# A change to a kernel

A Trainium2 kernel in raw Bass. Each change is traced through the code before it is run; then its result is given, and at the end why.

## The inputs

The reference program's inputs, by name, type and shape:

~~~text
x: float32 [8, 128, 256]
ctx_2048: float32 [8, 128, 256]
mask_Bx1x2048_fk1: float32 [8, 1, 256]
L0_xattn_Wq: float32 [128, 128]
L0_xattn_bq: float32 [128]
L0_xattn_Wk: float32 [128, 128]
L0_xattn_bk: float32 [128]
L0_xattn_Wv: float32 [128, 128]
L0_xattn_bv: float32 [128]
L0_ffn_w_gate: float32 [1024, 256]
L0_ffn_w_up: float32 [1024, 256]
L0_ffn_w_down: float32 [256, 1024]
~~~

## The kernel

This version passes the check below. Parts that the changes do not touch are left out, as marked.

~~~python
from contextlib import ExitStack
import concourse.bass as bass
from concourse import mybir
F32 = mybir.dt.float32
BF16 = mybir.dt.bfloat16
FP8 = mybir.dt.float8e4
I32 = mybir.dt.int32
ALU = mybir.AluOpType
ACT = mybir.ActivationFunctionType
X_AXIS = mybir.AxisListType.X
LN_EPS = 1e-5
NEG = 1000000.0
EXPONENT_BITS = 0x7F800000
ONE_EXPONENT = 1 << 23
def bass_xattn_mx_ffn(nc, x, ctx_in, mask, wq, bq, wk, bk, wv, bv, w_gate, w_up, w_down, out):
    B, C, T = x.shape
    S = ctx_in.shape[2]
    F = w_gate.shape[0]
    HEADS = 16
# ... lines 20 to 23 left out
    PC = 2 * T
# ... lines 25 to 27 left out
    MXB = 32
# ... lines 29 to 37 left out
    FILL = ROWS - MASK_ROW
    QR = 4
    GROUPS = [(0, 2), (2, 4), (4, 8)]
# ... lines 41 to 46 left out
    with ctx:
        def sb(name, shape, dt=F32):
            return ctx.enter_context(nc.sbuf_tensor(name, shape, dt))
        def sem(name):
            return ctx.enter_context(nc.semaphore(name))
# ... lines 52 to 70 left out
        ident = sb("ident", [128, 128])
        ident_b = sb("ident_b", [128, 128], BF16)
        stats = sb("stats", [C, B, 6])
        mv = sb("mv", [C, B, 2])
        var_e = sb("var_e", [C, B])
        rstd = sb("rstd", [C, B])
        mhalf = sb("mhalf", [C, B])
        qk_f = sb("qk_f", [C, 2, 2, PC])
        qk_r = sb("qk_r", [C, 2, 2, PC])
        qk_p = sb("qk_p", [C, 2, 2, 3, PC], BF16)
# ... lines 81 to 83 left out
        v_s = sb("v_s", [128, B * TH, HEADS, HD + 1])
# ... lines 85 to 91 left out
        num = sb("num", [C, 2, T])
        den = sb("den", [C, 2, T])
        NC = HEADS * T // 128
        tm_c = sb("tm_c", [128, B, NC])
        den_c = sb("den_c", [128, 2, NC])
        att = sb("att", [C, 2, T])
        stats2 = sb("stats2", [C, B, 6])
# ... lines 99 to 104 stand in the diff
        x_q = sb("x_q", [C, 2, T], BF16)
        x_qt = sb("x_qt", [128, TH, B * C], BF16)
        WCH = 12
        wf = sb("wf", [128, WCH, 512])
        w_am = sb("w_am", [128, WCH, 3, 512 // MXB])
        i_am = sb("i_am", [128, B, 3, F // MXB])
        i_q8 = sb("i_q8", [128, 2, F], FP8)
# ... lines 112 to 125 left out
        fill = over(wf, [B, 2 * FILL, T], BF16, at=4 * 512)
        mask2 = over(num, [B, 2, T])
        fill2 = fill.rearrange("b (i r) t -> b i r t", i=2)
        fill_r = over(den, [B, 2, T])
        x2 = xs
        w_y = over(qk_r, [128, 2, 512])
        w_m = over(qk_r, [128, 2, 512], at=2 * 512)
        w_gt = over(qk_f, [128, TH, F], BF16)
        w_ut = over(qk_f, [128, TH, F], BF16, at=F)
        w_dt = over(qk_p, [128, F // 128, T], BF16)
        i_q = over(qk_p, [128, 2, F], BF16, at=F)
        i_qt = over(qk_p, [128, 2, F], BF16, at=2 * F)
        inter = over(xn, [128, 2, F])
        y_s = over(cs, [128, 2, F])
        res = over(probs, [128, 2, T])
        s_bank = [ctx.enter_context(nc.psum_tensor(f"s_bank{i}", [128, 512], F32)) for i in range(2)]
        o_bank = [ctx.enter_context(nc.psum_tensor(f"o_bank{i}", [128, 512], F32)) for i in range(2)]
        r_bank = [ctx.enter_context(nc.psum_tensor(f"r_bank{i}", [128, 2, 512], F32)) for i in range(2)]
        def all_banks(i):
            if i < 4:
                return r_bank[i // 2][:, i % 2, :]
            return (s_bank + o_bank)[i - 4][:, :]
        ld_w = sem("ld_w"); ld_wq = sem("ld_wq"); ld_wv = sem("ld_wv"); ld_bv = sem("ld_bv"); ld_b = sem("ld_b"); ld_m = sem("ld_m"); ld_mr = sem("ld_mr"); ld_tc = sem("ld_tc")
        ld_tm = [sem(f"ld_tm{i}") for i in range(2)]
        ld_x = [sem(f"ld_x{p}") for p in range(PAIRS)]
        ld_c = [sem(f"ld_c{p}") for p in range(PAIRS)]
        ld_wf = [sem(f"ld_wf{i}") for i in range(3)]
        pool = sem("pool"); ones_set = sem("ones_set"); ring_zero = sem("ring_zero"); idents = sem("idents"); halves = sem("halves"); v_ones = sem("v_ones")
        fill_zero = sem("fill_zero"); o_zero = sem("o_zero"); smc_done = sem("smc_done")
        wt_done = sem("wt_done"); wt_copied = sem("wt_copied"); mt_done = sem("mt_done")
        fill_neg = sem("fill_neg"); fill_parts = sem("fill_parts"); fill_ones = sem("fill_ones"); fills = sem("fills")
        fill_wr = sem("fill_wr")
        mv_done = sem("mv_done"); rstd_done = sem("rstd_done"); xn_done = sem("xn_done")
        k_proj = sem("k_proj"); q_proj = sem("q_proj"); v_proj = sem("v_proj")
        kf_done = sem("kf_done"); qf_done = sem("qf_done"); v_done = sem("v_done")
        hi_done = sem("hi_done"); r_done = sem("r_done"); mid_done = sem("mid_done"); lo_done = sem("lo_done")
        r0_done = sem("r0_done"); lo0_done = sem("lo0_done")
        k_wr = [sem(f"k_wr{g}") for g in range(len(GROUPS))]
        q_wr = [sem(f"q_wr{p}") for p in range(PAIRS)]
        k_rd = [sem(f"k_rd{g}") for g in range(len(GROUPS))]
        q_rd = [sem(f"q_rd{i}") for i in range(QR)]
        qk1_done = sem("qk1_done"); max_done = sem("max_done")
        shift_split = sem("shift_split"); shift_tr = sem("shift_tr"); shift_copied = sem("shift_copied")
        shift_wr = sem("shift_wr"); shift_rd = [sem(f"shift_rd{i}") for i in range(2)]
        qk2_done = sem("qk2_done"); exp_done = sem("exp_done"); pv_done = sem("pv_done")
        o_copied = sem("o_copied"); att_wr = sem("att_wr"); num_rd = [sem(f"num_rd{i}") for i in range(2)]
# ... lines 172 to 181 stand in the diff
        LAG = 2
        UNITS = 8
        STEPS = B + LAG
# ... lines 185 to 200 stand in the diff
            return w_src(c).rearrange("p (k i) -> p k i", k=4)
        def w_dst(c):
            if c < 8:
                t = (w_gt, w_ut)[c // 4]
                return t[:, :, 256 * (c % 4):256 * (c % 4) + 256].rearrange("p h (k i) -> p k h i", i=128)
            c8 = c - 8
            return w_dt[:, 4 * (c8 % 2):4 * (c8 % 2) + 4, 128 * (c8 // 2):128 * (c8 // 2) + 128]
        def x_tr(b):
            bank = o_bank[0] if b + X_LAG < STEPS else (o_bank[0], o_bank[1])[b % 2]
            return bank[:, 256:256 + T // 2].bitcast(BF16)
        def blocks(ap):
            return ap.rearrange("p (n k) -> p n k", k=MXB)
        def per_block(ap):
            return ap.unsqueeze(2).to_broadcast([128, ap.shape[1], MXB])
        block = ctx.enter_context(nc.Block())
        @block.sync
        def _(sp):
# ... lines 218 to 224 left out
            def fill_rows(i, n):
                if i == 0:
                    cols, rows, done = slice(GROUPS[n][0] * T, GROUPS[n][1] * T), k_rows_d[n], k_wr[n]
                else:
                    cols, rows, done = slice(PC * n, PC * (n + 1)), q_rows_d[n], q_wr[n]
                sp.dma_start(rows[PRODS:ROWS // HD].rearrange("j d h t -> (j d) h t"),
                             fill_d[FILL * (1 - i):FILL * (2 - i), cols].unsqueeze(1)
                             .to_broadcast([FILL, HEADS, cols.stop - cols.start])).then_inc(done, 16)
            def write_part(p, i, part):
                if i == 0:
                    g = group_of(2 * p)
                    dst, done = k_rows_d[g][:, :, :, cols_of(2 * p, n=PC)], k_wr[g]
                else:
                    dst, done = q_rows_d[p], q_wr[p]
                dst = dst.rearrange("j d h t -> (d h) j t")[:, PLACES[i][part], :]
                src = qk_p[:, p % 2, i, part, :].unsqueeze(1).to_broadcast([C, dst.shape[1], PC])
                sp.dma_start(dst, src).then_inc(done, 16)
# ... lines 242 to 255 left out
            def read_q(b):
# ... lines 257 to 259 left out
                half = slice(T * (b % 2), T * (b % 2 + 1))
# ... lines 261 to 279 left out
            for part, done in enumerate((hi_done, mid_done)):
                sp.wait_ge(done, 1)
# ... lines 282 to 284 left out
            sp.dma_start(fill_d.rearrange("r (b t) -> b r t", t=T), fill).then_inc(fill_wr, 16)
# ... lines 286 to 311 left out
            def shift_write(b):
                sp.wait_ge(shift_copied, b + 1)
# ... lines 314 to 320 left out
            def att_write(b):
                sp.wait_ge(o_copied, 2 * b + 2)
# ... lines 323 to 325 left out
            def att_read(b):
                sp.wait_ge(att_wr, 64 * (b + 1))
                if b >= 2:
                    sp.wait_ge(att_done, b - 1)
                heads = att_d[b].rearrange("e g i d t -> (e g i) d t")
                sp.dma_start(den_c[:, b % 2, :], heads[:, HD, :].rearrange("h (c i) -> h c i", i=NC)
                             ).then_inc(den_rd[b % 2], 16)
                sp.dma_start(num[:, b % 2, :], heads[:, 0:HD, :]).then_inc(num_rd[b % 2], 16)
            def norm_rows(b):
                sp.wait_ge(norm_done, b + 1)
                sp.dma_start(norm_d[b].rearrange("h (c i) -> (h c) i", i=NC), den_c[:, b % 2, :]
                             ).then_inc(norm_wr, 16)
                sp.wait_ge(norm_wr, 16 * (b + 1))
                sp.dma_start(den[:, b % 2, :], norm_d[b].unsqueeze(1).to_broadcast([HEADS, HD, T])
                             ).then_inc(norm_rd[b % 2], 16)
            shift_write(0)
            shift_read(0)
            fill_rows(0, 2)
            fill_rows(1, 3)
            write_pair(3)
# ... lines 346 to 354 stand in the diff
                if k - 1 < B:
                    shift_write(k - 1)
                if QR <= k + 1 < B:
                    read_q(k + 1)
                if k >= LAG + 1:
                    att_read(k - LAG - 1)
                if k - 1 < B:
                    shift_read(k - 1)
                if k >= LAG + 1:
                    norm_rows(k - LAG - 1)
            for b in range(B):
                sp.wait_ge(res_done, b + 1)
                sp.dma_start(out[b], res[:, b % 2, :]).then_inc(stored[b % 2], 16)
            for i in range(2):
                sp.wait_ge(stored[i], 16 * B // 2)
        @block.gpsimd
        def _(gp):
            gp.memset(ident[:, :], 0.0).then_inc(pool, 1)
            gp.dma_start(mask2[:, 0, :], mask.rearrange("b a t -> (b a) t")).then_inc(ld_m, 16)
            gp.wait_ge(pool, 1)
            gp.affine_select(out=ident[:, :], in_=ident[:, :], compare_op=ALU.not_equal, fill=1.0,
# ... lines 376 to 378 left out
            gp.dma_start(tm_b[:, 0:PC], mask.rearrange("b a t -> a (b t)")[:, 0:PC].to_broadcast([128, PC])
                         ).then_inc(ld_tm[0], 16)
            def rstd_of(b0, b1, n):
                gp.wait_ge(mv_done, b1)
                gp.tensor_scalar(var_e[:, b0:b1], mv[:, b0:b1, 1], LN_EPS, 1.0, ALU.add, ALU.mult).then_inc(pool, 1)
# ... lines 384 to 387 left out
            gp.dma_start(mask_rows[:, :], mask.rearrange("b a (h t) -> (b a h) t", t=128)).then_inc(ld_mr, 16)
# ... lines 389 to 396 left out
            def remainder(p, i, n):
                gp.wait_ge(hi_done, n)
                gp.tensor_tensor(qk_r[:, p % 2, i, :], qk_f[:, p % 2, i, :], qk_p[:, p % 2, i, 0, :],
                                 ALU.subtract).then_inc(r_done, 1)
            def low_part(p, i, n):
                gp.wait_ge(mid_done, n)
                gp.tensor_tensor(qk_p[:, p % 2, i, 2, :], qk_r[:, p % 2, i, :], qk_p[:, p % 2, i, 1, :],
                                 ALU.subtract).then_inc(lo_done, 1)
            gp.memset(ident_b[:, :], 0.0).then_inc(pool, 1)
            gp.wait_ge(pool, 3)
            gp.affine_select(out=ident_b[:, :], in_=ident_b[:, :], compare_op=ALU.not_equal, fill=1.0,
                             base=0, pattern=[[-1, 128]], channel_multiplier=1).then_inc(idents, 1)
            rstd_of(2, 4, 4)
            rstd_of(4, B, 5)
# ... lines 411 to 475 stand in the diff
                act.wait_ge(done, p + 1)
                if p >= 2:
                    act.wait_ge(q_wr[p - 2] if i else k_wr[p - 2], 64)
                act.activation(qk_p[:, p % 2, i, 0, :], qk_f[:, p % 2, i, :], ACT.Copy).then_inc(hi_done, 1)
            def mid_part(p, i):
                if p < 2:
                    act.wait_ge(r0_done, 2 * p + i + 1)
                else:
                    act.wait_ge(r_done, 2 * (p - 2) + i + 1)
                act.activation(qk_p[:, p % 2, i, 1, :], qk_r[:, p % 2, i, :], ACT.Copy).then_inc(mid_done, 1)
            def masked_values(p):
# ... lines 487 to 489 left out
                for n in range(4):
                    act.activation(v_s[:, 4 * p + n, :, 0:HD],
                                   o_bank[0][:, C * n:C * (n + 1)].rearrange("s (h d) -> s h d", d=HD),
                                   ACT.Copy, scale=sm_col[:, 4 * p + n:4 * p + n + 1]).then_inc(v_done, 1)
            for i in range(2):
                act.wait_ge(wt_done, i + 1)
                act.activation(w_t[:, i, :].rearrange("p (d h) -> p h d", d=HD),
                               r_bank[0][:, i, 0:C].rearrange("p (h d) -> p h d", d=HD), ACT.Copy
# ... lines 498 to 501 left out
            act.activation(w_t[:, 2, :], r_bank[1][:, 0, 0:C], ACT.Copy).then_inc(wt_copied, 1)
            act.wait_ge(fill_parts, 1)
            act.activation(fill2[:, 0, 0:3:2, :], fill2[:, 0, 1:2, :].to_broadcast([B, 2, T]), ACT.Copy).then_inc(fills, 1)
            act.activation(fill2[:, 0, 3, :], fill2[:, 0, 4, :], ACT.Copy).then_inc(fills, 1)
            act.activation(fill2[:, 1, 3:6:2, :], fill2[:, 1, 1:2, :].to_broadcast([B, 2, T]), ACT.Copy
                           ).then_inc(fills, 1)
            act.activation(fill2[:, 1, 2, :], fill2[:, 1, 4, :], ACT.Copy).then_inc(fills, 1)
# ... lines 509 to 511 left out
            act.activation(sm_col[:, :], r_bank[1][:, 1, 0:B * TH], ACT.Copy).then_inc(smc_done, 1)
# ... lines 513 to 522 left out
                if p > 1:
                    mid_part(p, 0)
                    mid_part(p, 1)
            def copy_x_rows(b):
# ... lines 527 to 532 stand in the diff
                    act.wait_ge(shift_wr, 16 * (b - 1))
                act.activation(shift_t[:, b % 2, :], o_bank[1][0:48, 0:T // 2].bitcast(BF16),
                               ACT.Copy).then_inc(shift_copied, 1)
            def copy_outputs(b, gp):
# ... lines 537 to 541 left out
                act.activation(o_sb[:, 2 * gp:2 * gp + 2, :], o_bank[gp][:, :].rearrange("p (g t) -> p g t", t=T),
                               ACT.Copy).then_inc(o_copied, 1)
            for k in range(1, STEPS + 1):
                b = k - LAG
                for n in range(UNITS if k < STEPS else 2):
                    if 0 <= b < B:
                        for i2 in range(2):
                            u = 2 * (UNITS * b + n) + i2
                            act.wait_ge(qk2_done, u + 1)
                            if u >= PR:
                                act.wait_ge(pv_done, (u - PR) // 2 + 1)
                            act.activation(probs[:, u % PR, :, :], s_bank[i2][:, :].rearrange("p (e t) -> p e t", t=T),
# ... lines 554 to 569 stand in the diff
                        act.wait_ge(gu_done, u + 1)
# ... lines 571 to 577 stand in the diff
                        act.wait_ge(down_done, b - 1)
                    act.activation(i_qt[:, b % 2, :], all_banks(4 + b % 2).bitcast(BF16), ACT.Copy
                                   ).then_inc(itr_copied, 1)
                if STEPS - X_LAG <= i + X_AHEAD < B:
# ... lines 582 to 588 stand in the diff
                    ve.wait_ge(s_, n_)
            def mark(name, ins):
                chains[name][1] += 1
                ins.then_inc(chains[name][0], 1)
            def link(ins):
                mark("start", ins)
                own("start")
# ... lines 596 to 599 left out
            link(ve.tensor_scalar(mask2[:, 1, :], mask2[:, 0, :], NEG * SQRT_HD, -NEG * SQRT_HD, ALU.mult, ALU.add))
            mark("fill", ve.tensor_copy(fill2[:, :, 1, :], mask2))
            ve.wait_ge(ld_x[0], 16)
            for b in range(2):
                mark("start", ve.bn_stats(stats[:, b, :], xs[:, b, :]))
            own("fill")
            mark("fill", ve.tensor_tensor(fill_r, mask2, fill2[:, :, 1, :], ALU.subtract))
            own("start")
            for b in range(2):
                ve.bn_aggr(mv[:, b, :], stats[:, b, :]).then_inc(mv_done, 1)
            own("fill")
            mark("fill", ve.tensor_copy(fill2[:, :, 4, :], fill_r))
            ve.wait_ge(ld_b, 32)
            ve.wait_ge(ld_tm[0], 16)
            def masked_projection(p, i, psum, ready, done):
                ve.wait_ge(ready, p + 1)
                ve.scalar_tensor_tensor(qk_f[:, p % 2, i, :], psum[:, :], bias2[:, i:i + 1],
                                        tm_b[:, PC * p:PC * (p + 1)], ALU.add, ALU.mult).then_inc(done, 1)
            def normalised(b):
                ve.tensor_scalar(xn[:, b * T:(b + 1) * T], xs[:, b, :], mv[:, b, 0:1], rstd[:, b:b + 1],
                                 ALU.subtract, ALU.mult).then_inc(xn_done, 1)
# ... lines 621 to 635 left out
            ve.tensor_tensor(fill2[:, 1, 0, :], fill_r[:, 1, :], fill2[:, 1, 4, :], ALU.subtract).then_inc(fill_parts, 1)
# ... lines 637 to 663 left out
            ve.memset(o_bank[1][:, :], 0.0).then_inc(o_zero, 1)
# ... lines 665 to 680 left out
            def shift_op(b, n):
# ... lines 682 to 688 left out
                    mark("shift", ve.tensor_copy(hi, f))
                elif n == 1:
                    own("shift")
                    mark("shift", ve.tensor_tensor(r, f, hi, ALU.subtract))
                elif n == 2:
                    own("shift")
                    mark("shift", ve.tensor_copy(mid, r))
                else:
                    own("shift")
                    ve.tensor_tensor(lo, r, mid, ALU.subtract).then_inc(shift_split, 1)
            def norm_op(b, n):
                d = den_c[:, b % 2, :]
                if n == 5:
                    ve.wait_ge(den_rd[b % 2], 16 * (b // 2 + 1))
                    mark("norm", ve.reciprocal(d, d))
                elif n == 6:
                    if b == 0:
                        ve.wait_ge(ld_tc, 16 * B)
                    own("norm")
                    ve.tensor_tensor(d, d, tm_c[:, b, :], ALU.mult).then_inc(norm_done, 1)
            ACT_MAX = 7.5 / 64.0
            INV_SHIFT = 2 - 6
            def block_max(chain, am, y):
                mark(chain, ve.tensor_reduce(am[:, 0, :], blocks(y), op=ALU.max, axis=X_AXIS,
                                             apply_absolute_value=True))
            def block_exponent(chain, am):
                own(chain)
                ib = am.bitcast(I32)
                mark(chain, ve.tensor_scalar(ib[:, 0, :], ib[:, 0, :], EXPONENT_BITS, None, ALU.bitwise_and))
            def block_scales(chain, am, done=None):
                own(chain)
                ib = am.bitcast(I32)
                ve.tensor_scalar(ib[:, 1, :], ib[:, 0, :], -1.0, float((254 + INV_SHIFT) * ONE_EXPONENT),
                                 ALU.mult, ALU.add).then_inc(scale_inv, 1)
                last = ve.tensor_scalar(ib[:, 2, :], ib[:, 0, :], float(-INV_SHIFT * ONE_EXPONENT), None, ALU.add)
                if done is None:
                    mark(chain, last)
# ... lines 726 to 770 stand in the diff
                        ve.wait_ge(ld_wf[c // 4], 16)
                    block_max("wa", w_am[:, c, :, :], wf[:, c, :])
                elif n == 1:
# ... lines 774 to 786 stand in the diff
                    ve.tensor_scalar(m, m, 1.0 / 64.0, 1.5 * 2.0 ** 22, ALU.max, ALU.mult).then_inc(wm_done, 1)
            for k in range(STEPS):
                for n in range(UNITS):
                    if k < B:
# ... lines 791 to 797 left out
                    if 0 <= k - 3 < B:
                        norm_op(k - 3, n)
                    if 0 <= k - 4 < B:
                        x_first(k - 4, n)
# ... lines 802 to 828 stand in the diff
                        norm_op(k - 3, n)
                    if 0 <= k - 4 < B:
                        x_first(k - 4, n)
                    if 0 <= k - 5 < B:
                        x_second(k - 5, n)
                if i < B:
# ... lines 835 to 866 stand in the diff
            def transpose_w(i):
                pe.wait_ge((ld_w, ld_wq, ld_wv)[i], 16)
                pe.transpose(r_bank[i // 2][:, i % 2, 0:C], w_raw[:, i, :], ident[:, :]).then_inc(wt_done, 1)
            transpose_w(0)
# ... lines 871 to 885 left out
            def project_v(p):
# ... lines 887 to 892 left out
                for n in range(4):
# ... lines 894 to 896 left out
                    last = pe.matmul(o_bank[0][:, C * n:C * (n + 1)], ones_row[:, :], bv_row[:, :],
                                     start=False, stop=True)
                last.then_inc(v_proj, 1)
# ... lines 900 to 903 left out
            pe.transpose(r_bank[1][:, 1, 0:B * TH], mask_rows[:, :], ident[0:B * TH, 0:B * TH]).then_inc(mt_done, 1)
            def qk1(b, n):
# ... lines 906 to 917 left out
                for i2 in range(2):
                    for e in range(2):
                        last = pe.matmul(r_bank[m % 2][:, e, S * i2:S * (i2 + 1)],
                                         qs[:, b % QR, 2 * h4 + i2, e, 128 * th:128 * th + 128],
                                         ks[g][:, 2 * h4 + i2, cols_of(b)], start=True, stop=True)
                last.then_inc(qk1_done, 1)
# ... lines 924 to 937 left out
            def values(b, n):
# ... lines 939 to 943 left out
                    pe.wait_ge(o_zero, 1)
                if n % 4 == 0 and b >= 1:
                    pe.wait_ge(o_copied, 2 * (b - 1) + n // 4 + 1)
                if n == 0 and b + LAG - 1 >= X_LAG:
# ... lines 948 to 953 stand in the diff
                                     v_s[:, TH * b + sh, H2 * e + 2 * g + i2, :], probs[:, (2 * u + i2) % PR, e, :],
                                     start=(sh == 0), stop=(sh == 1))
                last.then_inc(pv_done, 1)
            def shift_transpose(b):
# ... lines 958 to 961 left out
                if b >= LAG:
                    pe.wait_ge(o_copied, 2 * (b + 1 - LAG))
                if b >= 1:
                    pe.wait_ge(shift_copied, b)
                for th in range(TH):
                    last = pe.transpose(o_bank[1][0:48, 64 * th:64 * th + 64].bitcast(BF16),
# ... lines 968 to 973 stand in the diff
                    pe.wait_ge(xq_copied, b)
                for th in range(TH):
                    last = pe.transpose(x_tr(b)[:, 128 * th:128 * th + 128],
                                        x_q[:, b % 2, 128 * th:128 * th + 128], ident_b[:, :])
                last.then_inc(xq_tr, 1)
            for k in range(STEPS):
                b = k - LAG
                for n in range(UNITS):
# ... lines 982 to 986 left out
                        project_v(PROJ_V_UNIT[UNITS * k + n])
                    if 0 <= b < B:
                        qk2(b, n)
                        if n >= 1:
# ... lines 991 to 1012 stand in the diff
                pe.wait_ge(xq_copied, b + 1)
                if u >= 2:
                    pe.wait_ge(inter_done, u - 1)
                for i, w in enumerate((w_gt, w_ut)):
                    for th in range(TH):
                        last = pe.matmul(all_banks(2 * (u % 2) + i), x_qt[:, th, b * C:(b + 1) * C],
                                         w[:, th, 512 * hf:512 * hf + 512], start=(th == 0), stop=(th == TH - 1))
                last.then_inc(gu_done, 1)
            def inner_transpose(b):
                pe.wait_ge(iq_done, b + 1)
                if b >= 2:
                    pe.wait_ge(itr_copied, b - 1)
                for i in range(F // 128):
                    last = pe.transpose(all_banks(4 + b % 2).bitcast(BF16)[:, 128 * i:128 * i + 128],
                                        i_q[:, b % 2, 128 * i:128 * i + 128], ident_b[:, :])
                last.then_inc(itr_done, 1)
            def down(b):
# ... lines 1030 to 1038 stand in the diff
                    gate_up(i, 0)
                    gate_up(i, 1)
                if i >= 2:
                    inner_transpose(i - 2)
                    down(i - 2)
                if STEPS - X_LAG <= i + X_AHEAD < B:
                    x_transpose(i + X_AHEAD)
# ... lines 1046 to 1062 left out
~~~

## The check

Each version is built for the chip and then run in the instruction-level simulator with its race detector on. The run must end, and the outputs must be finite and agree with the reference within bounds. A version can fail by a data race, a semaphore race, a deadlock, NaN or inf, wrong values, a read of memory that it has not written, or a refusal by the build. The simulator fills memory that was never written with NaN and refuses most reads of bytes that still belong to an earlier tile.

## Change 1, to the kernel above

~~~diff
--- before.py
+++ after.py
@@ -99,6 +99,7 @@
         mv2 = sb("mv2", [C, B, 2])
         var2 = sb("var2", [C, B])
         rstd2 = sb("rstd2", [C, B])
+        shift2 = sb("shift2", [C, B])
         xn2 = sb("xn2", [C, 2, T])
         x_am = sb("x_am", [C, B, 3, T // MXB])
         x_q8 = sb("x_q8", [C, 2, T], FP8)
@@ -172,10 +173,13 @@
         den_rd = [sem(f"den_rd{i}") for i in range(2)]; norm_done = sem("norm_done"); norm_wr = sem("norm_wr")
         norm_rd = [sem(f"norm_rd{i}") for i in range(2)]
         att_done = sem("att_done"); x2_done = sem("x2_done"); mv2_done = sem("mv2_done")
+        mean2_done = sem("mean2_done"); shift2_done = sem("shift2_done"); xn2_done = sem("xn2_done")
+        xam_done = sem("xam_done"); xy_done = sem("xy_done"); xq8_done = sem("xq8_done")
+        iam_done = sem("iam_done"); ys_done = sem("ys_done")
         var2_done = sem("var2_done"); rstd2_done = sem("rstd2_done")
         xq_done = sem("xq_done"); xq_tr = sem("xq_tr"); xq_copied = sem("xq_copied")
         wam_done = sem("wam_done"); wy_done = sem("wy_done"); wm_done = sem("wm_done"); wq_done = sem("wq_done")
-        scale_inv = sem("scale_inv"); pool_w = sem("pool_w"); wtr_done = sem("wtr_done"); wtr_act = sem("wtr_act"); wtr_dve = sem("wtr_dve")
+        scale_inv = sem("scale_inv"); pool_w = sem("pool_w"); wtr_done = sem("wtr_done"); wtr_copied = sem("wtr_copied")
         gu_done = sem("gu_done"); silu_done = sem("silu_done"); inter_done = sem("inter_done")
         iq8_done = sem("iq8_done"); iq_done = sem("iq_done"); itr_done = sem("itr_done"); itr_copied = sem("itr_copied")
         down_done = sem("down_done"); res_done = sem("res_done"); stored = [sem(f"stored{i}") for i in range(2)]
@@ -185,16 +189,16 @@
         SHIFT_UNIT = 2
         PROJ_UNIT = {5: 2, UNITS + 1: 3}
         PROJ_V_UNIT = {1: 0, 3: 1, 7: 2, UNITS + 3: 3}
-        X_LAG = 5
-        X_AHEAD = STEPS - X_LAG - 1
-        def weight_a(hs):
-            return hs - 2 if 0 <= hs - 2 < WCH else None
-        def weight_b(hs):
-            return hs - 4 if 0 <= hs - 4 < WCH else None
+        X_LAG = 6
+        X_AHEAD = STEPS - X_LAG
+        def chunk(hs, lag):
+            return hs - lag if 0 <= hs - lag < WCH else None
+        def transposed_by(hs):
+            return max(0, min(hs - 4, WCH))
         def w_q(c):
             return wf[:, c, 0:256].bitcast(BF16)
         def w_src(c):
-            return all_banks(c % 4).bitcast(BF16)[:, 0:512]
+            return o_bank[c % 2][:, 256:512].bitcast(BF16)
         def w_from(c):
             if c < 8:
                 return w_src(c).rearrange("p (k h i) -> p k h i", k=2, h=TH)
@@ -346,9 +350,6 @@
             read_k(2)
             sp.dma_start(wf[:, 8:12, :].rearrange("p (k c) n -> p k (c n)", k=2),
                          w_down.rearrange("(k p) i -> p k i", p=128)).then_inc(ld_wf[2], 16)
-            for b in range(B):
-                sp.dma_start(tm_c[:, b, :], mask[b].rearrange("a (c i) -> a c i", i=NC)
-                             .to_broadcast([HEADS, T // NC, NC])).then_inc(ld_tc, 16)
             for k in range(2, B + LAG + 1):
                 if k >= LAG + 1:
                     att_write(k - LAG - 1)
@@ -411,65 +412,97 @@
             gp.wait_ge(rstd_done, 3)
             for i in range(1, QR):
                 zero_ring(i)
+            for b in range(B):
+                gp.dma_start(tm_c[:, b, :], mask[b].rearrange("a (c i) -> a c i", i=NC)
+                             .to_broadcast([HEADS, T // NC, NC])).then_inc(ld_tc, 16)
             for p in range(2, PAIRS):
                 for i in range(2):
                     remainder(p, i, 2 * p + i + 1)
                 for i in range(2):
                     low_part(p, i, 2 * p + i + 1)
-            W_MAX = 6.0 / 64.0
             def weight_scaled(c):
                 gp.wait_ge(wam_done, c + 1)
                 if c >= 2:
                     gp.wait_ge(wq_done, c - 1)
                 gp.tensor_tensor(blocks(w_y[:, c % 2, :]), blocks(wf[:, c, :]), per_block(w_am[:, c, 1, :]),
-                                 ALU.mult).then_inc(pool_w, 1)
-                gp.wait_ge(pool_w, pool_count(c, 0))
-                gp.tensor_scalar(w_y[:, c % 2, :], w_y[:, c % 2, :], W_MAX, -W_MAX, ALU.min,
-                                 ALU.max).then_inc(wy_done, 1)
+                                 ALU.mult).then_inc(wy_done, 1)
             def weight_rounded(c):
                 gp.wait_ge(wm_done, c + 1)
                 gp.tensor_tensor(w_y[:, c % 2, :], w_y[:, c % 2, :], w_m[:, c % 2, :], ALU.add).then_inc(pool_w, 1)
-                gp.wait_ge(pool_w, pool_count(c, 1))
+                gp.wait_ge(pool_w, 2 * c + 1)
                 gp.tensor_tensor(w_y[:, c % 2, :], w_y[:, c % 2, :], w_m[:, c % 2, :],
                                  ALU.subtract).then_inc(pool_w, 1)
-                gp.wait_ge(pool_w, pool_count(c, 2))
+                gp.wait_ge(pool_w, 2 * c + 2)
                 gp.tensor_tensor(blocks(w_q(c)), blocks(w_y[:, c % 2, :]), per_block(w_am[:, c, 2, :]),
                                  ALU.mult).then_inc(wq_done, 1)
-            def pool_count(c, op):
-                scaled = c + 1 if op == 0 else min(c + 2, WCH)
-                rounded = max(c - 2 + 1, 0) if op == 0 else c
-                return scaled + 2 * rounded + (0 if op == 0 else op)
             def residual(b):
+                gp.wait_ge(num_rd[b % 2], 16 * (b // 2 + 1))
+                gp.wait_ge(norm_rd[b % 2], 16 * (b // 2 + 1))
+                gp.tensor_tensor(att[:, b % 2, :], num[:, b % 2, :], den[:, b % 2, :], ALU.mult
+                                 ).then_inc(att_done, 1)
                 gp.wait_ge(att_done, b + 1)
                 gp.tensor_tensor(x2[:, b, :], xs[:, b, :], att[:, b % 2, :], ALU.add).then_inc(x2_done, 1)
             def rstd2_of(b):
                 gp.wait_ge(mv2_done, b + 1)
                 gp.tensor_scalar(var2[:, b:b + 1], mv2[:, b, 1:2], LN_EPS, 1.0, ALU.add, ALU.mult
                                  ).then_inc(var2_done, 1)
+                gp.tensor_scalar(shift2[:, b:b + 1], mv2[:, b, 0:1], -1.0, 0.0, ALU.mult, ALU.add
+                                 ).then_inc(mean2_done, 1)
                 gp.wait_ge(var2_done, b + 1)
                 gp.tensor_tensor(rstd2[:, b:b + 1], var2[:, b:b + 1], mhalf[:, 0:1], ALU.pow).then_inc(rstd2_done, 1)
+                gp.wait_ge(rstd2_done, b + 1)
+                gp.wait_ge(mean2_done, b + 1)
+                gp.tensor_tensor(shift2[:, b:b + 1], shift2[:, b:b + 1], rstd2[:, b:b + 1], ALU.mult
+                                 ).then_inc(shift2_done, 1)
+            def rows_scaled(b):
+                gp.wait_ge(xam_done, b + 1)
+                gp.tensor_tensor(blocks(xn2[:, b % 2, :]), blocks(xn2[:, b % 2, :]), per_block(x_am[:, b, 1, :]),
+                                 ALU.mult).then_inc(xy_done, 1)
+            def rows_back(b):
+                gp.wait_ge(xq8_done, b + 1)
+                if b >= 2:
+                    gp.wait_ge(xq_tr, b - 1)
+                gp.tensor_tensor(blocks(x_q[:, b % 2, :]), blocks(x_q8[:, b % 2, :]), per_block(x_am[:, b, 2, :]),
+                                 ALU.mult).then_inc(xq_done, 1)
             for k in range(STEPS):
                 for half in range(2):
                     hs = 2 * k + half
-                    if weight_b(hs) is not None:
-                        weight_rounded(weight_b(hs))
-                    if weight_a(hs) is not None:
-                        weight_scaled(weight_a(hs))
+                    if chunk(hs, 4) is not None:
+                        weight_rounded(chunk(hs, 4))
+                    if half == 0 and 0 <= k - 6 < B:
+                        rows_back(k - 6)
                     if half == 0 and 0 <= k - 4 < B:
                         residual(k - 4)
+                    if half == 1 and 0 <= k - 5 < B:
+                        rows_scaled(k - 5)
+                    if half == 1 and 0 <= k - 4 < B:
                         rstd2_of(k - 4)
-            def scaled_back(b):
+                    if chunk(hs, 2) is not None:
+                        weight_scaled(chunk(hs, 2))
+            def inner_scaled(b):
+                gp.wait_ge(iam_done, b + 1)
+                gp.tensor_tensor(blocks(y_s[:, b % 2, 0:F // 2]), blocks(inter[:, b % 2, 0:F // 2]),
+                                 per_block(i_am[:, b, 1, 0:F // 2 // MXB]), ALU.mult).then_inc(ys_done, 1)
+            def inner_back(b):
                 gp.wait_ge(iq8_done, b + 1)
                 if b >= 2:
                     gp.wait_ge(itr_done, b - 1)
                 gp.tensor_tensor(blocks(i_q[:, b % 2, :]), blocks(i_q8[:, b % 2, :]), per_block(i_am[:, b, 2, :]),
                                  ALU.mult).then_inc(iq_done, 1)
             for i in range(B + 1):
-                if STEPS + i - 4 < B:
-                    residual(STEPS + i - 4)
-                    rstd2_of(STEPS + i - 4)
+                k = STEPS + i
+                if k - 6 < B:
+                    rows_back(k - 6)
+                if k - 4 < B:
+                    residual(k - 4)
                 if i >= 1:
-                    scaled_back(i - 1)
+                    inner_scaled(i - 1)
+                if k - 5 < B:
+                    rows_scaled(k - 5)
+                if k - 4 < B:
+                    rstd2_of(k - 4)
+                if i >= 1:
+                    inner_back(i - 1)
         @block.scalar
         def _(act):
             def high_part(p, i, done):
@@ -527,6 +560,17 @@
                 act.wait_ge(xq_tr, b + 1)
                 act.activation(x_qt[:, :, b * C:(b + 1) * C], x_tr(b).rearrange("p (h c) -> p h c", c=C),
                                ACT.Copy).then_inc(xq_copied, 1)
+            def normalised(b):
+                act.wait_ge(shift2_done, b + 1)
+                if b >= 2:
+                    act.wait_ge(xq8_done, b - 1)
+                act.activation(xn2[:, b % 2, :], x2[:, b, :], ACT.Identity, bias=shift2[:, b:b + 1],
+                               scale=rstd2[:, b:b + 1]).then_inc(xn2_done, 1)
+            def copy_weight(c):
+                act.wait_ge(wtr_done, c + 1)
+                if c == 0:
+                    act.wait_ge(r_done, 4)
+                act.activation(w_dst(c), w_from(c), ACT.Copy).then_inc(wtr_copied, 1)
             def copy_shift(b):
                 act.wait_ge(shift_tr, b + 1)
                 if b >= 2:
@@ -554,16 +598,26 @@
                                            ACT.Exp, scale=1.0 / SQRT_HD).then_inc(exp_done, 1)
                     if n == 0 and 0 <= k - 1 - X_LAG < B:
                         copy_x_rows(k - 1 - X_LAG)
+                    if n == 0 and k < STEPS and 0 <= k - 5 < B:
+                        normalised(k - 5)
+                    if n == 4 and chunk(2 * k, 5) is not None:
+                        copy_weight(chunk(2 * k, 5))
+                    if n == 7 and chunk(2 * k + 1, 5) is not None:
+                        copy_weight(chunk(2 * k + 1, 5))
                     if n == 1 and 0 <= b - 1 < B:
                         copy_outputs(b - 1, 1)
                     if n == SHIFT_UNIT and 0 <= k - 1 < B:
                         copy_shift(k - 1)
                     if n == 5 and 0 <= b < B:
                         copy_outputs(b, 0)
-            for c in range(1, WCH, 2):
-                act.wait_ge(wtr_done, c + 1)
-                act.activation(w_dst(c), w_from(c), ACT.Copy).then_inc(wtr_act, 1)
-            for i in range(B + 2):
+            def result(b):
+                act.wait_ge(down_done, b + 1)
+                if b >= 2:
+                    act.wait_ge(stored[b % 2], 16 * (b // 2))
+                act.activation(res[:, b % 2, :], all_banks(6 + b % 2)[:, 0:T], ACT.Copy).then_inc(res_done, 1)
+            for i in range(B + 3):
+                if STEPS + i - 5 < B:
+                    normalised(STEPS + i - 5)
                 if i < B:
                     for hf in range(2):
                         u = 2 * i + hf
@@ -571,7 +625,9 @@
                         if u >= 2:
                             act.wait_ge(inter_done, u - 1)
                         act.activation(sg[:, u % 2, :], all_banks(2 * (u % 2)), ACT.Silu).then_inc(silu_done, 1)
-                if i >= 2:
+                if i >= 3:
+                    result(i - 3)
+                if 2 <= i < B + 2:
                     b = i - 2
                     act.wait_ge(itr_done, b + 1)
                     if b >= 2:
@@ -582,7 +638,7 @@
                     copy_x_rows(i + X_AHEAD)
         @block.vector
         def _(ve):
-            chains = {name: [sem(f"dve_{name}"), 0] for name in ("start", "fill", "shift", "norm", "x", "wa", "wb", "inner")}
+            chains = {name: [sem(f"dve_{name}"), 0] for name in ("start", "fill", "shift", "norm", "x", "wa", "wb", "inner", "max")}
             def own(name):
                 s_, n_ = chains[name]
                 if n_:
@@ -726,45 +782,27 @@
                 else:
                     last.then_inc(done, 1)
             def x_first(b, n):
-                if n == 2:
-                    ve.wait_ge(num_rd[b % 2], 16 * (b // 2 + 1))
-                    ve.wait_ge(norm_rd[b % 2], 16 * (b // 2 + 1))
-                    if b >= 2:
-                        ve.wait_ge(x2_done, b - 1)
-                    ve.tensor_tensor(att[:, b % 2, :], num[:, b % 2, :], den[:, b % 2, :], ALU.mult
-                                     ).then_inc(att_done, 1)
-                elif n == 5:
+                if n == 4:
                     ve.wait_ge(x2_done, b + 1)
                     mark("x", ve.bn_stats(stats2[:, b, :], x2[:, b, :]))
-                elif n == 6:
+                elif n == 5:
                     own("x")
                     ve.bn_aggr(mv2[:, b, :], stats2[:, b, :]).then_inc(mv2_done, 1)
             def x_second(b, n):
                 y, am = xn2[:, b % 2, :], x_am[:, b, :, :]
-                if n == 0:
-                    ve.wait_ge(rstd2_done, b + 1)
-                    mark("x", ve.tensor_scalar(y, x2[:, b, :], mv2[:, b, 0:1], rstd2[:, b:b + 1],
-                                               ALU.subtract, ALU.mult))
-                elif n == 1:
-                    own("x")
+                if n == 1:
+                    ve.wait_ge(xn2_done, b + 1)
                     block_max("x", am, y)
                 elif n == 2:
                     block_exponent("x", am)
                 elif n == 3:
-                    block_scales("x", am)
-                elif n == 4:
-                    own("x")
-                    mark("x", ve.tensor_tensor(blocks(y), blocks(y), per_block(am[:, 1, :]), ALU.mult))
-                elif n == 5:
-                    own("x")
-                    mark("x", ve.tensor_scalar(x_q8[:, b % 2, :], y, ACT_MAX, -ACT_MAX, ALU.min, ALU.max,
-                                               saturate=False))
-                elif n == 6:
-                    own("x")
+                    block_scales("x", am, done=xam_done)
+                elif n == 7:
+                    ve.wait_ge(xy_done, b + 1)
                     if b >= 2:
-                        ve.wait_ge(xq_tr, b - 1)
-                    ve.tensor_tensor(blocks(x_q[:, b % 2, :]), blocks(x_q8[:, b % 2, :]), per_block(am[:, 2, :]),
-                                     ALU.mult).then_inc(xq_done, 1)
+                        ve.wait_ge(xq_done, b - 1)
+                    ve.tensor_scalar(x_q8[:, b % 2, :], y, ACT_MAX, -ACT_MAX, ALU.min, ALU.max,
+                                     saturate=False).then_inc(xq8_done, 1)
             def weight_scales(c, n):
                 if n == 0:
                     if c % 4 == 0:
@@ -774,13 +812,17 @@
                     block_exponent("wa", w_am[:, c, :, :])
                 elif n == 2:
                     block_scales("wa", w_am[:, c, :, :], done=wam_done)
+            W_MAX = 6.0 / 64.0
             def weight_grid(c, n):
-                m = w_m[:, c % 2, :]
+                y, m = w_y[:, c % 2, :], w_m[:, c % 2, :]
                 if n == 1:
                     ve.wait_ge(wy_done, c + 1)
+                    mark("wb", ve.tensor_scalar(y, y, W_MAX, -W_MAX, ALU.min, ALU.max))
+                elif n == 2:
+                    own("wb")
                     if c >= 2:
                         ve.wait_ge(wq_done, c - 1)
-                    mark("wb", ve.tensor_scalar(m.bitcast(I32), w_y[:, c % 2, :].bitcast(I32), EXPONENT_BITS, None,
+                    mark("wb", ve.tensor_scalar(m.bitcast(I32), y.bitcast(I32), EXPONENT_BITS, None,
                                                 ALU.bitwise_and))
                 elif n == 3:
                     own("wb")
@@ -802,27 +844,19 @@
                     if 0 <= k - 5 < B:
                         x_second(k - 5, n)
                     hs = 2 * k + n // 4
-                    if weight_a(hs) is not None:
-                        weight_scales(weight_a(hs), n % 4)
-                    if weight_b(hs) is not None:
-                        weight_grid(weight_b(hs), n % 4)
+                    if chunk(hs, 2) is not None:
+                        weight_scales(chunk(hs, 2), n % 4)
+                    if chunk(hs, 3) is not None:
+                        weight_grid(chunk(hs, 3), n % 4)
                     if 0 <= k - 1 < B and n < 2:
                         shift_op(k - 1, 2 * n + 1)
-            for c in range(0, WCH, 2):
-                ve.wait_ge(wtr_done, c + 1)
-                ve.tensor_copy(w_dst(c), w_from(c)).then_inc(wtr_dve, 1)
             def inner(b, hf):
                 u = 2 * b + hf
                 ve.wait_ge(silu_done, u + 1)
                 ve.tensor_tensor(inter[:, b % 2, 512 * hf:512 * hf + 512], sg[:, u % 2, :],
                                  all_banks(2 * (u % 2) + 1), ALU.mult).then_inc(inter_done, 1)
-            def finish(b):
-                ve.wait_ge(down_done, b + 1)
-                if b >= 2:
-                    ve.wait_ge(stored[b % 2], 16 * (b // 2))
-                ve.tensor_tensor(res[:, b % 2, :], x2[:, b, :], all_banks(6 + b % 2)[:, 0:T], ALU.add
-                                 ).then_inc(res_done, 1)
-            for i in range(B + 3):
+            half = F // 2
+            for i in range(B + 1):
                 k = STEPS + i
                 def attention_rest(n):
                     if 0 <= k - 3 < B:
@@ -835,32 +869,33 @@
                     inner(i, 0)
                 attention_rest(0)
                 attention_rest(1)
-                if 1 <= i <= B:
-                    block_scales("inner", i_am[:, i - 1, :, :])
+                if i >= 1:
+                    block_scales("max", i_am[:, i - 1, :, :], done=iam_done)
                 if i < B:
                     inner(i, 1)
                 attention_rest(2)
-                if 1 <= i <= B:
-                    own("inner")
-                    mark("inner", ve.tensor_tensor(blocks(y_s[:, (i - 1) % 2, :]), blocks(inter[:, (i - 1) % 2, :]),
-                                                   per_block(i_am[:, i - 1, 1, :]), ALU.mult))
+                if i >= 1:
+                    b = i - 1
+                    ve.wait_ge(iam_done, b + 1)
+                    mark("inner", ve.tensor_tensor(blocks(y_s[:, b % 2, half:F]), blocks(inter[:, b % 2, half:F]),
+                                                   per_block(i_am[:, b, 1, half // MXB:F // MXB]), ALU.mult))
                 attention_rest(3)
                 attention_rest(4)
-                if i >= 3:
-                    finish(i - 3)
-                if 1 <= i <= B:
-                    own("inner")
-                    if i >= 3:
-                        ve.wait_ge(iq_done, i - 2)
-                    ve.tensor_scalar(i_q8[:, (i - 1) % 2, :], y_s[:, (i - 1) % 2, :], ACT_MAX, -ACT_MAX, ALU.min,
-                                     ALU.max, saturate=False).then_inc(iq8_done, 1)
                 if i < B:
                     ve.wait_ge(inter_done, 2 * i + 2)
-                    block_max("inner", i_am[:, i, :, :], inter[:, i % 2, :])
+                    block_max("max", i_am[:, i, :, :], inter[:, i % 2, :])
                 attention_rest(5)
+                if i >= 1:
+                    own("inner")
+                    ve.wait_ge(ys_done, b + 1)
+                    if b >= 2:
+                        ve.wait_ge(iq_done, b - 1)
+                    ve.tensor_scalar(i_q8[:, b % 2, :], y_s[:, b % 2, :], ACT_MAX, -ACT_MAX, ALU.min,
+                                     ALU.max, saturate=False).then_inc(iq8_done, 1)
                 attention_rest(6)
+                attention_rest(7)
                 if i < B:
-                    block_exponent("inner", i_am[:, i, :, :])
+                    block_exponent("max", i_am[:, i, :, :])
         @block.tensor
         def _(pe):
             pe.wait_ge(idents, 1)
@@ -948,6 +983,8 @@
                     pe.wait_ge(xq_copied, b + LAG - X_LAG)
                 if n == 4 and b <= B - 2:
                     pe.wait_ge(shift_copied, b + 2)
+                if n in (2, 6) and transposed_by(2 * (b + LAG) - (n == 2)):
+                    pe.wait_ge(wtr_copied, transposed_by(2 * (b + LAG) - (n == 2)))
                 for j in range(4):
                     e, i2 = j % 2, j // 2
                     last = pe.matmul(o_bank[g // 2][32 * j:32 * j + HD + 1, T * (g % 2):T * (g % 2 + 1)],
@@ -968,6 +1005,12 @@
                                         shift_p[:, b % 2, 2 * th:2 * th + 2, :, :].rearrange("p e s g -> p (e s g)"),
                                         ident_b[:, :])
                 last.then_inc(shift_tr, 1)
+            def weight_transpose(c):
+                pe.wait_ge(wq_done, c + 1)
+                for i in range(4):
+                    last = pe.transpose(w_src(c)[:, 128 * i:128 * i + 128], w_q(c)[:, 128 * i:128 * i + 128],
+                                        ident_b[:, :])
+                last.then_inc(wtr_done, 1)
             def x_transpose(b):
                 pe.wait_ge(xq_done, b + 1)
                 if b >= 1:
@@ -991,22 +1034,19 @@
                             values(b, n - 1)
                     if n == SHIFT_UNIT and 0 <= k - 1 < B:
                         shift_transpose(k - 1)
+                    if n == 3 and chunk(2 * k, 5) is not None:
+                        pe.wait_ge(o_copied, 2 * b)
+                        weight_transpose(chunk(2 * k, 5))
+                    if n == 6 and chunk(2 * k + 1, 5) is not None:
+                        pe.wait_ge(o_copied, 2 * b + 1)
+                        weight_transpose(chunk(2 * k + 1, 5))
                 if 0 <= b < B:
                     values(b, UNITS - 1)
                 if 0 <= k - X_LAG < B:
                     pe.wait_ge(o_copied, 2 * b + 1)
+                    pe.wait_ge(wtr_copied, transposed_by(2 * k + 1))
                     x_transpose(k - X_LAG)
             pe.wait_ge(max_done, UNITS * B)
-            for c in range(WCH):
-                pe.wait_ge(wq_done, c + 1)
-                if c >= 4:
-                    pe.wait_ge(wtr_act if c % 2 else wtr_dve, (c - 4) // 2 + 1)
-                for i in range(4):
-                    last = pe.transpose(w_src(c)[:, 128 * i:128 * i + 128], w_q(c)[:, 128 * i:128 * i + 128],
-                                        ident_b[:, :])
-                last.then_inc(wtr_done, 1)
-            pe.wait_ge(wtr_act, WCH // 2)
-            pe.wait_ge(wtr_dve, WCH // 2)
             pe.wait_ge(o_copied, 2 * B)
             def gate_up(b, hf):
                 u = 2 * b + hf
@@ -1030,9 +1070,10 @@
                 pe.wait_ge(itr_copied, b + 1)
                 if b >= 2:
                     pe.wait_ge(res_done, b - 1)
+                pe.matmul(all_banks(6 + b % 2)[:, 0:T], ident[:, :], x2[:, b, :], start=True, stop=False)
                 for i in range(F // 128):
                     last = pe.matmul(all_banks(6 + b % 2)[:, 0:T], i_qt[:, b % 2, 128 * i:128 * i + 128],
-                                     w_dt[:, i, :], start=(i == 0), stop=(i == F // 128 - 1))
+                                     w_dt[:, i, :], start=False, stop=(i == F // 128 - 1))
                 last.then_inc(down_done, 1)
             for i in range(B + 2):
                 if i < B:
~~~

### Trace

1. The hunks, in order.
- New SBUF `shift2` [C, B]; eight new semaphores; `wtr_act` and `wtr_dve` become `wtr_copied`.
- `X_LAG` 6, `X_AHEAD` = STEPS − 6; `chunk`, `transposed_by`; `w_src(c)` moves to `o_bank[c % 2][:, 256:512]`.
- The `tm_c` loads move from SP to GpSimd (`ld_tc`).
- GpSimd: the `w_y` clamp leaves, `pool_w` counts change; the `att` product, `shift2`, `rows_scaled`, `rows_back`, `inner_scaled` arrive.
- ScalarE: `normalised` (`xn2`), `copy_weight` inside the attention loop, `result` (`res`).
- VectorE: chain "max"; shorter `x_first` and `x_second`; the clamp in `weight_grid` at lag 3; `finish` removed; `y_s` split in halves.
- TensorE: `weight_transpose` inside the loop, `wtr_copied` waits, an identity matmul of `x2` in `down`.

2. Numbers. GROUPS ends at 8, so B = 8, STEPS = 10, X_AHEAD = 4, PAIRS = 4. T = 256 from the 512-column bank viewed with `t=T` as two groups; F = 1024. Chunk c is scaled at hs = c+2, gridded at c+3, rounded at c+4, transposed and copied at c+5, so hs runs 5 to 16.

3. `pool_w`. Only `weight_rounded` increments it now, twice per chunk: waits 1, 2 for c = 0 and 23, 24 for c = 11. Each wait follows its own increment directly. `weight_scaled(c)` at hs = c+2 waits `wq_done >= c-1`, given by `weight_rounded(c-2)` earlier in the same half. VectorE's clamp waits `wy_done`, and `wm_done` comes after two `own("wb")` links, so the add on `w_y` sees the clamped value.

4. Banks for `weight_transpose`. Chunk 0: k = 2, n = 6, b = 0, `o_bank[0]`, wait `o_copied >= 1`, which is `copy_outputs(0, 0)`. Chunk 1: k = 3, n = 3, b = 1, `o_bank[1]`, wait `o_copied >= 2`, which is `copy_outputs(0, 1)`. Does that transpose overlap `copy_shift(k-1)`, which reads `o_bank[1][0:48, 0:128]`? `shift_transpose(2)` is issued at n = 2, `values(1, 2)` at n = 3, then `weight_transpose(1)` writes all 128 partitions of the same bank. The printed wait on `shift_copied, b + 2` sits at `values` n == 4, after it. The Trainium skill, PSUM — Partial Sum Buffer, says two engines in one bank and quadrant collide even at disjoint columns. Lines 939 to 943 and 982 to 986 are left out, so a covering wait cannot be excluded. This stays a possible bank conflict.

5. Return of the bank. `values` at n = 6 of k = 3 waits `transposed_by(6)` = 2, chunks 0 and 1, before the matmuls write columns 256 onward of `o_bank[1]`. At n = 2 of k = 3 it waits `transposed_by(5)` = 1, chunk 0. But `values(b, 0)` and `values(b, 1)` write the low half of `o_bank[0]`; they wait `o_copied` for `copy_outputs(b-1, 0)`, which ScalarE issues at n = 5, before `copy_weight` at n = 7. `values(b, 0)` at k = 3 has no printed wait on `wtr_copied >= 1`. Its other waits are left out; an exp wait for a later ScalarE instruction would cover it. For k ≥ 6, `x_transpose` waits `transposed_by(2k+1)`, 9 at k = 6, which includes chunk 8 in the same columns.

6. Destinations of `copy_weight`. `w_gt` and `w_ut` lie over `qk_f`, `w_dt` over `qk_p`. Chunk 0 waits `r_done >= 4`, all four GpSimd remainders for p = 2, 3, the last printed readers of `qk_f`. For c ≥ 8 the writes hit the first 2048 of 6144 bf16 columns of `qk_p`, slot 0, read by the `write_part` DMAs of pair 2. No printed wait on `k_wr` or `q_wr` stands in `copy_weight`. Chunk 8 is copied at k = 6, after ScalarE waited on `qk2_done` for batch 4, which belongs to pair 2. That chain runs through the left-out reads of q and k rows, so it is likely ordered but not shown.

7. `att`, removed wait. The old VectorE product had `ve.wait_ge(x2_done, b - 1)`. The new `residual(b)` writes `att[:, b % 2, :]` with waits only on `num_rd` and `norm_rd`. The earlier reader is the add of `residual(b-2)`. Between them GpSimd runs `rstd2_of(b-2)`, waiting `mv2_done >= b-1`, and VectorE gives that after `ve.wait_ge(x2_done, b + 1)` for batch b−2. The chain closes it. `att_read(b)` still waits `att_done, b - 1` for `num`.

8. `xn2` and `x_q8`. `normalised(b)` waits `shift2_done`, which follows `rstd2_done` and `mean2_done`, and `xq8_done >= b-1` for the slot's last reader. `rows_scaled` waits `xam_done`; that is raised by the second instruction of `block_scales`, while it reads `x_am[:, b, 1, :]` written by the first, which increments only `scale_inv`. The old VectorE reader and `weight_scaled` used this pattern, but that does not show the order; it rests on the two VectorE instructions completing in queue order. `x_q8` waits `xy_done` and `xq_done`; `rows_back` waits `xq8_done` and `xq_tr`. In the tail `attention_rest(7)` supplies n == 7 for batches 5, 6, 7, so `xq8_done` reaches 8.

9. Tail order. GpSimd i = 1: `rows_back(5)`, `residual(7)`, `inner_scaled(0)` waiting `iam_done >= 1`, `rows_scaled(6)`. VectorE i = 1: `inner(1,0)`, `block_max` for batch 6 after `xn2_done >= 7`, `block_scales("max")`. `normalised(6)` leads ScalarE's i = 1 and needs `rstd2_of(6)` from GpSimd i = 0 and `xq8_done >= 5` from k = 9. The `i_q8` clamp waits `ys_done >= 1`, and `inner_back(0)` comes after `rstd2_of(7)`, whose `mv2_done >= 8` is raised at `attention_rest(5)`, before that clamp. TensorE transposes batches 0 to 3 in the loop and 4 to 7 at i = 0 to 3; `x_transpose(4)` needs `rows_back(4)` at GpSimd i = 0. `result(i-3)` precedes the `i_qt` copy that waits `down_done`. No cycle appears.

10. `inter` reuse. `inner_scaled(b)` on GpSimd now reads `inter[:, b % 2, 0:512]`. The next writer is `inner(b+2, 0)` at VectorE i = b+2, after the wait `ys_done >= b+1` at i = b+1. That orders it. For `y_s`: `inner_scaled(b)` overwrites the half read by the clamp of b−2; `inner_back(b-2)` earlier on GpSimd waited `iq8_done >= b-1`.

11. PSUM in the tail. `x_tr(b)` for b ≥ 4 is `o_bank[b % 2][:, 256:384]`, and `down(b)` writes `all_banks(6 + b % 2)`, the same banks. At i = 2 TensorE issues `down(0)` into `o_bank[0]`, then `x_transpose(6)` into `o_bank[0]`, waiting `xq_done` and `xq_copied >= 6` only. `down(0)` raises `down_done` = 1, so ScalarE's `result(0)` at its i = 3 reads `o_bank[0][:, 0:T]`. Is it ordered against that transpose? ScalarE's i = 2 ends with `copy_x_rows(6)`, which waits `xq_tr >= 7`, so `result(0)` follows the transpose. The same holds for `result(1)` after `copy_x_rows(7)`. `down(2)` waits `res_done >= 1`, later than `copy_x_rows(6)`. The group in `down` is complete before the transpose clears bank bits.

12. Operands. The fp32 identity matmul takes `start=True`, and the bf16 matmuls add onto it. Whether the builder allows mixed dtypes in one group, the Trainium skill does not say. GpSimd touches no PSUM. `x2[:, b, :]` reaches TensorE through the chain from `x2_done` to `xq_done`.

13. Weighing. Counts, values and queue order check out in the printed lines. The open point is step 4: `weight_transpose` of odd chunks writes `o_bank[1]` with only the `o_copied` and `wq_done` waits printed, while `copy_shift(k-1)` reads quadrants 0 and 1 of that bank, first at k = 3. The unseen exp wait in `values(b, 2)` precedes `copy_shift` in ScalarE's order, since `copy_shift` follows the n = 2 exps. Step 5 is a weaker candidate. The forecast is a PSUM bank conflict.

Verdict before the run: it fails with a data race (chance of passing: 42 in 100).

### Result

The version failed with a data race.

~~~text
PsumBankConflict: PSUM bank conflict (core 0): PE WRITE(o_bank1) and the earlier Activation READ(o_bank1) both use PSUM bank 3, partitions 0-31, and nothing orders them: the earlier instruction is Activation instruction #68 and engine PE is only synchronized with Activation instructions through #67.
Prior Instruction I-826 : ACT Activation wait:S[shift_wr]>=16 out=[dt.bfloat16@shift_t_set:[[512, 48], [1, 256]]] in=[dt.bfloat16@o_bank1_set:[[1024, 48], [1, 256]], 0, 1, 0] func=ActivationFunctionType.Copy  update:S[shift_copied]++1
Current Instruction I-2424 :  PE Matmult wait:S[wq_done]>=2 out=[dt.bfloat16@o_bank1_set+512:[[1024, 128], [1, 128]]] in=[dt.bfloat16@ident_b_set:[[128, 128], [1, 128]], dt.bfloat16@wf_set+1024:[[12288, 128], [1, 128]]] start_tensor_calc=True stop_tensor_calc=True is_transpose=True tile_size=(128, 128) tile_position=(0, 0) 
~~~

## Trying a fix

Step 4 found it: nothing orders `weight_transpose(1)` (`wq_done` 2) after `copy_shift(2)` (`shift_wr` 16), Activation #68, in `o_bank[1]`. The same slip: `values(b, 4)` opens this bank, yet its `wtr_copied` wait stands at n == 6. Both waits belong before the bank's first write.

~~~diff
--- before.py
+++ after.py
@@ -984,6 +984,6 @@
                 if n == 4 and b <= B - 2:
                     pe.wait_ge(shift_copied, b + 2)
-                if n in (2, 6) and transposed_by(2 * (b + LAG) - (n == 2)):
-                    pe.wait_ge(wtr_copied, transposed_by(2 * (b + LAG) - (n == 2)))
+                if n in (0, 4) and transposed_by(2 * (b + LAG) - (n == 0)):
+                    pe.wait_ge(wtr_copied, transposed_by(2 * (b + LAG) - (n == 0)))
                 for j in range(4):
                     e, i2 = j % 2, j // 2
@@ -1036,4 +1036,5 @@
                         shift_transpose(k - 1)
                     if n == 3 and chunk(2 * k, 5) is not None:
+                        pe.wait_ge(shift_copied, k)
                         pe.wait_ge(o_copied, 2 * b)
                         weight_transpose(chunk(2 * k, 5))
~~~

At k = 3 the new wait asks for three shift copies, the last being the reader named. `values(b, 4)` then waits for the odd chunk that ScalarE copies after its unit 4 exps; those likely need only products already issued, so no cycle appears. At n == 0 the wait concerns the preceding step's even chunk. The remaining risk is a second fault in the tail or in overlaid buffers, whose guards are partly left out; passing is more likely than not. Chance of passing: 70 in 100.

The patched version passed the check.

The run confirms that the waits close the reported race without a deadlock; the patched version was not run on a chip. It cures the fault and gives up the overlap of the odd chunk's transpose with the shift copy, and of its copy with `values(b, 4)`. The moved `wtr_copied` waits were not tested alone, so they are not proven needed. "opens this bank" is false for the whole step: `shift_transpose` at `SHIFT_UNIT` 2 and the odd chunk's `weight_transpose` at n == 3 write it earlier, so in `o_bank[1]` neither wait stands before the first write of the step.

## Why change 1 failed

The rule comes from the Trainium skill, PSUM — Partial Sum Buffer: two engines that use one bank and quadrant at the same time collide even at disjoint columns. On a chip such an overlap raises a collision error, and the colliding read mostly returns wrong data.

Before the change, `w_src` lay in `r_bank`, and the next printed TensorE write to `o_bank[1]` after the shift's transpose was, from k = 2 on, in `values`, behind `pe.wait_ge(shift_copied, b + 2)`. Change 1 put the odd chunk's transpose ahead of that wait.

The trace in hindsight. Step 4 decided it; its doubt about a hidden wait is settled, since none covered the pair. Step 5's doubt about `values(b, 0)` was not run alone, but the patched version waits for that copy at `n in (0, 4)`. Its remark that an exp wait "would cover it" likely holds: `values(1, 0)` reads the `probs` of the exps at k = 3, n = 0, which ScalarE issues after `copy_weight(0)` at k = 2, n = 7, though that wait is in left-out lines. Step 5 missed the same question for `o_bank[1]`: ScalarE issues the odd chunk's `copy_weight` after the n = 4 exps, so an exp wait in `values(b, 4)` would not cover it. Steps 6 and 8 rested on left-out lines and queue order, step 12 on unknown builder behaviour; the patched version keeps those lines and passes the check.

To carry over. When a TensorE write and the read of its result are moved into spare columns of a PSUM bank that is in use, list the other accesses to that bank and quadrant, in the same trip and in the neighbouring ones. Check that waits order each access by another engine against the new write, and likewise against the new read; disjoint columns give no protection.
